# A change to a kernel

A Trainium2 kernel in Tile for eight cores. Each change is traced through the code before it is run; then its result is given, and at the end why.

## The inputs

From the reference program:

~~~python
kernel_name = 'mk_adj_resnorm_d2_adj_r2_97401a'
~~~

The reference program's inputs, by name, type and shape, before any split over the cores:

~~~text
x: bfloat16 [8, 1024, 384]
adj: bfloat16 [8, 1024, 1024]
L0_gnn_Wq: bfloat16 [384, 384]
L0_gnn_Wk: bfloat16 [384, 384]
L0_gnn_Wv: bfloat16 [384, 384]
L0_gnn_bv: bfloat16 [384]
L0_gnn_Wo: bfloat16 [384, 384]
L0_gnn_bo: bfloat16 [384]
L1_gnn_Wq: bfloat16 [384, 384]
L1_gnn_Wk: bfloat16 [384, 384]
L1_gnn_Wv: bfloat16 [384, 384]
L1_gnn_bv: bfloat16 [384]
L1_gnn_Wo: bfloat16 [384, 384]
L1_gnn_bo: bfloat16 [384]
~~~

## The kernel

This version passes the check below.

~~~python
import concourse.bass as bass
from concourse import mybir
from concourse.masks import make_identity
AF = mybir.ActivationFunctionType
OP = mybir.AluOpType
BF = mybir.dt.bfloat16
F32 = mybir.dt.float32
NTOK, D, H = 1024, 384, 12
SCALE = D ** -0.5
EPS = 1e-5
POOL_MUL = (6,)
NP = 14
RANKS = ("core_a", "core_b", "hbm")
def input_shard_spec():
    return {"x": (RANKS, None, None), "adj": (RANKS, None, None)}
def kernel(tc, ins, outs):
    nc = tc.nc
    out = outs[0]
    from contextlib import ExitStack
    with ExitStack() as es:
        cp = es.enter_context(tc.tile_pool(name="const", bufs=1))
        pp = es.enter_context(tc.tile_pool(name="pring", bufs=NP))
        ep = es.enter_context(tc.tile_pool(name="every", bufs=1))
        wp = es.enter_context(tc.tile_pool(name="work", bufs=2))
        ps_s = es.enter_context(tc.tile_pool(name="ps_s", bufs=3, space=bass.MemoryType.PSUM))
        ps_m = es.enter_context(tc.tile_pool(name="ps_m", bufs=1, space=bass.MemoryType.PSUM))
        ps_o = es.enter_context(tc.tile_pool(name="ps_o", bufs=1, space=bass.MemoryType.PSUM))
        xT0 = cp.tile([128, 3, NTOK], BF, name="xT0")
        xT1 = xT0
        xn0 = cp.tile([128, 8, D], BF, name="xn0")
        xn1 = cp.tile([128, 8, D], BF, name="xn1")
        adjT = cp.tile([128, 8, NTOK], BF, name="adjT")
        W = {}
        x = ins["x"]
        adj = ins["adj"]
        for l in range(2):
            for n in ("Wq", "Wk", "Wv", "Wo"):
                W[n, l] = cp.tile([128, 3, D], BF, name=f"{n}{l}")
        def loadw(n, l, lo=0, hi=D):
            nc.sync.dma_start_transpose(out=W[n, l][:, :, lo:hi], in_=ins[f"L{l}_gnn_{n}"][lo:hi, :])
        def loadx(c):
            nc.sync.dma_start_transpose(out=xT0[:, :, c * 512:(c + 1) * 512], in_=x[0, c * 512:(c + 1) * 512, :])
        def loada(c, k0, k1):
            nc.sync.dma_start_transpose(out=adjT[:, k0:k1, c * 512:(c + 1) * 512],
                                        in_=adj[0, c * 512:(c + 1) * 512, k0 * 128:k1 * 128])
        loadw("Wq", 0, 0, 128)
        loadw("Wk", 0, 0, 128)
        loadx(0)
        loada(0, 0, 4)
        loadw("Wv", 0)
        loadx(1)
        loada(0, 4, 8)
        loadw("Wq", 0, 128, 384)
        loadw("Wk", 0, 128, 384)
        loada(1, 0, 8)
        loadw("Wo", 0)
        for n in ("Wq", "Wk", "Wv", "Wo"):
            loadw(n, 1)
        nc.sync.dma_start(out=xn0[:], in_=x[0].rearrange("(a p) d -> p a d", p=128))
        bvt, cpad = {}, {}
        for l in range(2):
            bvt[l] = cp.tile([128, 3], BF, name=f"bv{l}")
            nc.scalar.dma_start(out=bvt[l][:], in_=ins[f"L{l}_gnn_bv"].rearrange("(a p) -> p a", p=128))
        bo = cp.tile([1, 2, D], BF, name="bo")
        for l in range(2):
            nc.scalar.dma_start(out=bo[:, l, :], in_=ins[f"L{l}_gnn_bo"].rearrange("(a p) -> a p", a=1))
        ident = cp.tile([128, 128], BF, name="ident")
        ident2 = cp.tile([128, 128], BF, name="ident2")
        make_identity(nc, ident[:])
        nc.gpsimd.tensor_scalar(ident2[:], ident[:], 2.0, 0.0, OP.mult, OP.add)
        idb = [ident2, ident]
        ones = cp.tile([128, 128], BF, name="ones")
        nc.gpsimd.memset(ones[:], 1.0)
        sel = cp.tile([128, 128], BF, name="sel")
        nc.gpsimd.memset(sel[:], 0.0)
        nc.gpsimd.memset(sel[0:1, :], 1.0)
        half = cp.tile([128, 4], F32, name="half")
        nc.gpsimd.memset(half[:], -0.5)
        for l in range(2):
            cpad[l] = cp.tile([128, D], BF, name=f"cpad{l}")
            nc.gpsimd.memset(cpad[l][:], 0.0)
        qT = cp.tile([128, 3, NTOK], BF, name="qT")
        kT = cp.tile([128, 2, 3, NTOK], BF, name="kT")
        V = cp.tile([128, 2, 8, D], BF, name="V")
        OT = cp.tile([128, 3, NTOK], BF, name="OT")
        E1 = cp.tile([128, 8, NTOK], BF, name="E1")
        E = [adjT, E1]
        mine = xn0
        def on_pe(l, c, g, kt):
            return kt == 0 or (l == 0 and c == 0 and g == 0 and kt < 4)
        def mtile():
            return ps_m.tile([128, 512], F32, name="misc")
        def exp_bias(kt, c, eng):
            cs = slice(c * 512, (c + 1) * 512)
            e1 = wp.tile([128, 512], F32, name="e1")
            nc.scalar.activation(e1[:], adjT[:, kt, cs], AF.Exp)
            eng.tensor_tensor(E[0][:, kt, cs], e1[:], e1[:], OP.mult)
            nc.gpsimd.tensor_copy(E[1][:, kt, cs], e1[:])
        def rowbias(l):
            p = mtile()
            for j in range(3):
                nc.tensor.matmul(p[0:1, 0:D], bvt[l][:, j:j + 1], W["Wo", l][:, j, :], start=(j == 0), stop=(j == 2))
            nc.vector.tensor_tensor(cpad[l][0:1, :], p[0:1, 0:D], bo[0:1, l, :], OP.add)
        def proj(l, xT, wn, g, c, p, act=False):
            for j in range(3):
                nc.tensor.matmul(p, W[wn, l][:, j, g * 128:(g + 1) * 128], xT[:, j, c * 512:(c + 1) * 512],
                                 start=(j == 0), stop=(j == 2))
            if wn == "Wq":
                nc.vector.tensor_scalar_mul(qT[:, g, c * 512:(c + 1) * 512], p, SCALE)
            elif act:
                nc.scalar.copy(kT[:, l, g, c * 512:(c + 1) * 512], p)
            else:
                nc.vector.tensor_copy(kT[:, l, g, c * 512:(c + 1) * 512], p)
        def q_proj(l, xT, g, c):
            proj(l, xT, "Wq", g, c, mtile()[:])
        def k_proj(l, xT, g, c):
            proj(l, xT, "Wk", g, c, mtile()[:])
        def v_proj(l, xT, t):
            p = mtile()
            for j in range(3):
                nc.tensor.matmul(p[:, 0:D], xT[:, j, t * 128:(t + 1) * 128], W["Wv", l][:, j, :],
                                 start=(j == 0), stop=(j == 2))
            nc.vector.tensor_copy(V[:, l, t, :], p[:, 0:D])
        def scores(l, c, g, kt):
            P = pp.tile([128, 4, 512], BF, name="P")
            cs = slice(c * 512, (c + 1) * 512)
            pe = on_pe(l, c, g, kt)
            Ss = []
            for hp in range(2):
                S = ps_s.tile([128, 2, 512], F32, name="S")
                Ss.append(S)
                for i in range(2):
                    r = 32 * (2 * hp + i)
                    nc.tensor.matmul(S[:, i, :], kT[r:r + 32, l, g, kt * 128:(kt + 1) * 128],
                                     qT[r:r + 32, g, cs], start=True, stop=not pe)
            for hp in range(2):
                S = Ss[hp]
                if pe:
                    for i in range(2):
                        nc.tensor.matmul(S[:, i, :], idb[l][:], adjT0[:, cs] if kt == 0 else adjT[:, kt, cs],
                                         start=False, stop=True)
                Ph = P[:, 2 * hp:2 * hp + 2, :]
                nc.scalar.activation(Ph, S[:], AF.Exp)
                if not pe:
                    eng = nc.gpsimd if kt in POOL_MUL else nc.vector
                    eng.tensor_tensor(Ph, Ph, E[l][:, kt, cs].unsqueeze(1).broadcast_to([128, 2, 512]), OP.mult)
            return P
        def av(l, g, kt, P, OZ, half, first, last):
            qs = slice(half * 256, (half + 1) * 256)
            for h in range(4):
                hh = 4 * g + h
                nc.tensor.matmul(OZ[32 * h:32 * h + 32, 0:256], V[:, l, kt, hh * 32:hh * 32 + 32], P[:, h, qs],
                                 start=first, stop=False, skip_group_check=True)
            for h in range(4):
                nc.tensor.matmul(OZ[32 * h:32 * h + 32, 256:512], ones[:, 0:32], P[:, h, qs],
                                 start=False, stop=last, skip_group_check=True)
        def normalize(c, g, half, OZ):
            T1 = wp.tile([128, 256], F32, name="T1")
            R = wp.tile([128, 8], F32, name="R")
            T2 = wp.tile([128, 256], F32, name="T2")
            nc.vector.transpose(T1[:], OZ[:, 256:512])
            nc.vector.reciprocal(R[:], T1[:].rearrange("p (b k) -> p b k", k=32)[:, :, 0])
            nc.vector.transpose(T2[:], R[:].unsqueeze(2).broadcast_to([128, 8, 32]))
            q0 = c * 512 + half * 256
            nc.vector.tensor_tensor(OT[:, g, q0:q0 + 256], OZ[:, 0:256], T2[:], OP.mult)
        KT_AV = [kt for kt in range(8) if kt not in POOL_MUL] + list(POOL_MUL)
        done = {}
        avq = []
        open_ = {}
        closed = set()
        bgq = []
        state = dict(step=0)
        held = {}
        def add_av(l, c, stream):
            for g in range(3):
                if g in stream:
                    avq.extend((l, c, g, kt, (0, 1)) for kt in KT_AV)
                else:
                    avq.extend((l, c, g, kt, (h,)) for h in range(2) for kt in KT_AV)
        def emit_av(cap, lag):
            n = 0
            while avq and n < cap:
                l, c, g, kt, halves = avq[0]
                if (l, c, g, kt) not in done or state["step"] - done[l, c, g, kt][1] < lag:
                    break
                first, last = kt == KT_AV[0], kt == KT_AV[-1]
                if first and n and len(halves) == 1:
                    break
                avq.pop(0)
                P = done[l, c, g, kt][0]
                for h in halves:
                    if first:
                        open_[l, c, g, h] = (ps_m if len(halves) == 2 and h == 1 else ps_o).tile(
                            [128, 512], F32, name="misc" if len(halves) == 2 and h == 1 else "OZ")
                    if len(halves) == 2:
                        held[l, c, g] = not last
                    av(l, g, kt, P, open_[l, c, g, h], h, first, last)
                    n += 1
                    if last:
                        normalize(c, g, h, open_.pop((l, c, g, h)))
                        closed.add((l, c, g, h))
                if last and len(halves) == 1:
                    break
        def emit_bg(k):
            while bgq and k > 0 and bgq[0][0]() and not any(held.values()):
                bgq.pop(0)[1]()
                k -= 1
        def steps(l, c, order, cap=3, lag=2, bg=1):
            for n, (g, kt) in enumerate(order):
                done[l, c, g, kt] = (scores(l, c, g, kt), state["step"])
                state["step"] += 1
                emit_av(cap, lag)
                emit_bg(bg(n) if callable(bg) else bg)
        def chunk_done(l, c):
            return lambda: all((l, c, g, h) in closed for g in range(3) for h in range(2))
        ysb = {}
        def finish_mm(l, tt):
            p = mtile()
            y = p[:, 0:D]
            ts_ = slice(tt * 128, (tt + 1) * 128)
            for g in range(3):
                nc.tensor.matmul(y, OT[:, g, ts_], W["Wo", l][:, g, :], start=(g == 0), stop=False)
            nc.tensor.matmul(y, sel[:], cpad[l][:], start=False, stop=True)
            ys = wp.tile([128, D], F32, name="ys")
            nc.vector.tensor_tensor(ys[:], y, (xn0 if l == 0 else xn1)[:, tt, :], OP.add)
            return ys
        def finish(l, tt, dst):
            ys = finish_mm(l, tt)
            st = wp.tile([128, 6], F32, name="st")
            mv = wp.tile([128, 2], F32, name="mv")
            rs = wp.tile([128, 1], F32, name="rs")
            ve = wp.tile([128, 1], F32, name="ve")
            nc.vector.bn_stats(st[:], ys[:])
            nc.vector.bn_aggr(mv[:], st[:])
            nc.vector.tensor_scalar_add(ve[:], mv[:, 1:2], EPS)
            nc.gpsimd.tensor_tensor(rs[:], ve[:], half[:, 0:1], OP.pow)
            nc.vector.tensor_scalar(dst[:, tt, :], ys[:], mv[:, 0:1], rs[:], OP.subtract, OP.mult)
        def to_xT(tt):
            pb = mtile()[:].bitcast(BF)
            for j in range(3):
                nc.tensor.transpose(pb[:, j * 128:(j + 1) * 128], xn1[:, tt, j * 128:(j + 1) * 128], ident[:])
            nc.vector.tensor_copy(xT1[:, :, tt * 128:(tt + 1) * 128],
                                  pb[:, 0:D].rearrange("p (j k) -> p j k", j=3))
        def close0(c):
            cond = chunk_done(0, c)
            fs = [lambda t=t: finish(0, 4 * c + t, xn1) for t in range(4)]
            fs += [lambda t=t: to_xT(4 * c + t) for t in range(4)]
            fs += [lambda g=g: k_proj(1, xT1, g, c) for g in range(2)]
            fs += [lambda t=t: v_proj(1, xT1, 4 * c + t) for t in range(4)]
            fs += [lambda: k_proj(1, xT1, 2, c)]
            fs += [lambda g=g: q_proj(1, xT1, g, c) for g in range(3)]
            bgq.extend((cond, f) for f in fs)
        coll = {}
        def send(i):
            ev = ep.tile([128, 8, 2 * D], BF, name="every")
            stk = ExitStack()
            cc = stk.enter_context(tc.collective(replica_groups=[list(range(8))], shared_outs=[ev[:]], sems=1))
            (recv,) = cc.sems
            cc.remote_dma_broadcast_einops(ev[:], mine[:, 2 * i:2 * i + 2, :].rearrange("p t d -> p (t d)"),
                                           remote_sem=recv, repeat="R p f -> S p R f")
            coll[i] = (ev, stk, cc, recv)
        def store(i):
            ev, stk, cc, recv = coll.pop(i)
            cc.wait_inc(recv, 16, acquire=[ev[:]])
            stk.close()
            for r in range(8):
                eng = nc.sync if (r % 2 == 0 or i < 2) else nc.scalar
                eng.dma_start(out=out[r, i * 256:(i + 1) * 256, :].rearrange("(t p) d -> p t d", p=128),
                              in_=ev[:, r, :].rearrange("p (t d) -> p t d", t=2))
        ORD0 = [(g, kt) for g in range(3) for kt in range(8)]
        ORD1 = ([(0, kt) for kt in range(4)] + [(1, kt) for kt in range(4)] + [(0, kt) for kt in range(4, 8)]
                + [(1, kt) for kt in range(4, 8)] + [(2, kt) for kt in range(8)])
        always = lambda: True
        adjT0 = adjT[:, 0, :]
        for l in range(2):
            for c in range(2):
                add_av(l, c, () if (l, c) == (1, 0) else (2,))
        with tc.manual_schedule(engines={mybir.EngineType.PE}):
            p0 = ps_s.tile([128, 2, 512], F32, name="S")
            proj(0, xT0, "Wq", 0, 0, p0[:, 0, :])
            proj(0, xT0, "Wk", 0, 0, p0[:, 1, :], act=True)
            for kt in range(4, 8):
                exp_bias(kt, 0, nc.vector)
            bgq.extend((always, f) for f in
                       [lambda: k_proj(0, xT0, 0, 1)] + [lambda t=t: v_proj(0, xT0, t) for t in range(8)])
            for g in (1, 2):
                bgq.append((always, lambda g=g: k_proj(0, xT0, g, 0)))
                bgq.append((always, lambda g=g: q_proj(0, xT0, g, 0)))
                bgq.append((always, lambda g=g: k_proj(0, xT0, g, 1)))
                if g == 1:
                    bgq.extend((always, lambda kt=kt: exp_bias(kt, 0, nc.gpsimd)) for kt in range(1, 4))
            bgq.extend((always, lambda g=g: q_proj(0, xT0, g, 1)) for g in range(3))
            bgq.extend((always, lambda l=l: rowbias(l)) for l in range(2))
            bgq.extend((always, lambda kt=kt: exp_bias(kt, 1, nc.gpsimd)) for kt in range(1, 8))
            steps(0, 0, ORD0, bg=lambda n: 2)
            close0(0)
            steps(0, 1, ORD0, bg=lambda n: 1 + n % 2)
            assert not bgq
            close0(1)
            steps(1, 0, ORD1, bg=lambda n: 3 if n < 8 else 1)
            assert not bgq
            cond = chunk_done(1, 0)
            bgq.extend((cond, lambda t=t: finish(1, t, mine)) for t in range(4))
            bgq.append((cond, lambda: send(0)))
            bgq.extend([(cond, lambda: None)] * 5)
            bgq.append((cond, lambda: store(0)))
            bgq.append((cond, lambda: send(1)))
            steps(1, 1, ORD0)
            emit_bg(99)
            emit_av(99, 0)
            emit_av(99, 0)
            assert not avq and not bgq
            store(1)
            for i in (2, 3):
                finish(1, 2 * i, mine)
                finish(1, 2 * i + 1, mine)
                send(i)
                store(i)
~~~

## The check

Each version is built for the chip and then run in the instruction-level simulator with its race detector on. The run must end, and the outputs must be finite and agree with the reference within bounds. A version can fail by a data race, a semaphore race, a deadlock, NaN or inf, wrong values, a read of memory that it has not written, or a refusal by the build. The simulator fills memory that was never written with NaN and refuses most reads of bytes that still belong to an earlier tile. Tile gives a tile its slot at its first write; tiles of one tag take their slots in the order in which the code first writes them, while other ready work may be reordered; a deadlock over slots is found when the kernel is built. The race detector takes semaphore waits and drains, with what follows from them, as order. Queue order serves between TensorE's matmuls and transposes, except in the row-tile case below; on another engine it does not order a compute instruction's write after an earlier compute instruction's read, whatever the distance. It also counts as data races, when nothing orders them, two engines on one PSUM bank and 32-partition quadrant, reads included; two matmuls from different row tiles of one tiling mode into one bank and quadrant; and two Pool instructions in which different Q7 cores both read or both write the same 16 partitions, the cores being counted from each operand's start partition. A wait on an engine's compute instruction covers its earlier compute instructions. Most reads of SBUF or PSUM bytes last written under another tensor's name are refused, padding included.

## Change 1, to the kernel above

~~~diff
--- before.py
+++ after.py
@@ -8,7 +8,7 @@
 NTOK, D, H = 1024, 384, 12
 SCALE = D ** -0.5
 EPS = 1e-5
-POOL_MUL = (6,)
+POOL_MUL = (4,)
 NP = 14
 RANKS = ("core_a", "core_b", "hbm")
 def input_shard_spec():
@@ -112,16 +112,21 @@
             else:
                 nc.vector.tensor_copy(kT[:, l, g, c * 512:(c + 1) * 512], p)
         def q_proj(l, xT, g, c):
+            provided.add(("q", l, g, c))
             proj(l, xT, "Wq", g, c, mtile()[:])
         def k_proj(l, xT, g, c):
+            provided.add(("k", l, g, c))
             proj(l, xT, "Wk", g, c, mtile()[:])
         def v_proj(l, xT, t):
+            provided.add(("v", l, t))
             p = mtile()
             for j in range(3):
                 nc.tensor.matmul(p[:, 0:D], xT[:, j, t * 128:(t + 1) * 128], W["Wv", l][:, j, :],
                                  start=(j == 0), stop=(j == 2))
             nc.vector.tensor_copy(V[:, l, t, :], p[:, 0:D])
         def scores(l, c, g, kt):
+            need(("k", l, g, kt // 4), "scores")
+            need(("q", l, g, c), "scores")
             P = pp.tile([128, 4, 512], BF, name="P")
             cs = slice(c * 512, (c + 1) * 512)
             pe = on_pe(l, c, g, kt)
@@ -167,7 +172,7 @@
         done = {}
         avq = []
         open_ = {}
-        closed = set()
+        closed = {}
         bgq = []
         state = dict(step=0)
         held = {}
@@ -186,6 +191,10 @@
                 first, last = kt == KT_AV[0], kt == KT_AV[-1]
                 if first and n and len(halves) == 1:
                     break
+                if ("v", l, kt) not in provided:
+                    if lag:
+                        break
+                    need(("v", l, kt), "av")
                 avq.pop(0)
                 P = done[l, c, g, kt][0]
                 for h in halves:
@@ -198,21 +207,29 @@
                     n += 1
                     if last:
                         normalize(c, g, h, open_.pop((l, c, g, h)))
-                        closed.add((l, c, g, h))
+                        closed[l, c, g, h] = state["step"]
                 if last and len(halves) == 1:
                     break
+        provided = set()
+        def need(key, why):
+            while key not in provided:
+                if any(held.values()) or not bgq[0][0](force=True):
+                    emit_av(1, 0)
+                else:
+                    print("forced", key, why, state["step"], bgq[0][2] if len(bgq[0]) > 2 else "")
+                    bgq.pop(0)[1]()
         def emit_bg(k):
             while bgq and k > 0 and bgq[0][0]() and not any(held.values()):
                 bgq.pop(0)[1]()
                 k -= 1
-        def steps(l, c, order, cap=3, lag=2, bg=1):
+        def steps(l, c, order, cap=3, lag=3, bg=1):
             for n, (g, kt) in enumerate(order):
                 done[l, c, g, kt] = (scores(l, c, g, kt), state["step"])
                 state["step"] += 1
                 emit_av(cap, lag)
                 emit_bg(bg(n) if callable(bg) else bg)
         def chunk_done(l, c):
-            return lambda: all((l, c, g, h) in closed for g in range(3) for h in range(2))
+            return lambda force=False: all(closed.get((l, c, g, h), 1 << 30) + (0 if force else 2) <= state["step"] for g in range(3) for h in range(2))
         ysb = {}
         def finish_mm(l, tt):
             p = mtile()
@@ -237,14 +254,19 @@
             nc.vector.tensor_scalar(dst[:, tt, :], ys[:], mv[:, 0:1], rs[:], OP.subtract, OP.mult)
         def to_xT(tt):
             pb = mtile()[:].bitcast(BF)
-            for j in range(3):
-                nc.tensor.transpose(pb[:, j * 128:(j + 1) * 128], xn1[:, tt, j * 128:(j + 1) * 128], ident[:])
-            nc.vector.tensor_copy(xT1[:, :, tt * 128:(tt + 1) * 128],
-                                  pb[:, 0:D].rearrange("p (j k) -> p j k", j=3))
+            for i in range(2):
+                for j in range(3):
+                    nc.tensor.transpose(pb[:, (2 * j + i) * 128:(2 * j + i + 1) * 128],
+                                        xn1[:, tt + i, j * 128:(j + 1) * 128], ident[:])
+            nc.vector.tensor_copy(xT1[:, :, tt * 128:(tt + 2) * 128],
+                                  pb[:, 0:2 * D].rearrange("p (j k) -> p j k", j=3))
         def close0(c):
             cond = chunk_done(0, c)
-            fs = [lambda t=t: finish(0, 4 * c + t, xn1) for t in range(4)]
-            fs += [lambda t=t: to_xT(4 * c + t) for t in range(4)]
+            fs = [lambda t=t: finish(0, 4 * c + t, xn1) for t in range(3)]
+            fs.append(lambda: to_xT(4 * c))
+            fs.append(lambda: finish(0, 4 * c + 3, xn1))
+            fs.append(lambda: None)
+            fs.append(lambda: to_xT(4 * c + 2))
             fs += [lambda g=g: k_proj(1, xT1, g, c) for g in range(2)]
             fs += [lambda t=t: v_proj(1, xT1, 4 * c + t) for t in range(4)]
             fs += [lambda: k_proj(1, xT1, 2, c)]
@@ -270,12 +292,13 @@
         ORD0 = [(g, kt) for g in range(3) for kt in range(8)]
         ORD1 = ([(0, kt) for kt in range(4)] + [(1, kt) for kt in range(4)] + [(0, kt) for kt in range(4, 8)]
                 + [(1, kt) for kt in range(4, 8)] + [(2, kt) for kt in range(8)])
-        always = lambda: True
+        always = lambda force=False: True
         adjT0 = adjT[:, 0, :]
         for l in range(2):
             for c in range(2):
                 add_av(l, c, () if (l, c) == (1, 0) else (2,))
         with tc.manual_schedule(engines={mybir.EngineType.PE}):
+            provided.update([("q", 0, 0, 0), ("k", 0, 0, 0)])
             p0 = ps_s.tile([128, 2, 512], F32, name="S")
             proj(0, xT0, "Wq", 0, 0, p0[:, 0, :])
             proj(0, xT0, "Wk", 0, 0, p0[:, 1, :], act=True)
@@ -294,10 +317,10 @@
             bgq.extend((always, lambda kt=kt: exp_bias(kt, 1, nc.gpsimd)) for kt in range(1, 8))
             steps(0, 0, ORD0, bg=lambda n: 2)
             close0(0)
-            steps(0, 1, ORD0, bg=lambda n: 1 + n % 2)
+            steps(0, 1, ORD0, bg=lambda n: 1)
             assert not bgq
             close0(1)
-            steps(1, 0, ORD1, bg=lambda n: 3 if n < 8 else 1)
+            steps(1, 0, ORD1, bg=lambda n: 1)
             assert not bgq
             cond = chunk_done(1, 0)
             bgq.extend((cond, lambda t=t: finish(1, t, mine)) for t in range(4))
@@ -306,9 +329,10 @@
             bgq.append((cond, lambda: store(0)))
             bgq.append((cond, lambda: send(1)))
             steps(1, 1, ORD0)
+            while avq:
+                emit_av(99, 0)
+            state["step"] += 2
             emit_bg(99)
-            emit_av(99, 0)
-            emit_av(99, 0)
             assert not avq and not bgq
             store(1)
             for i in (2, 3):
~~~

### Trace

1. The hunks in order.
 - `POOL_MUL` 6→4: `KT_AV` becomes 0,1,2,3,5,6,7,4, and the Pool multiplies kt 4.
 - q/k/v projections record keys in `provided`; `scores` calls `need`.
 - `closed` becomes a dict of step numbers.
 - `emit_av` gates on v; `need` pops `bgq` or emits av; lag 2→3.
 - `chunk_done` waits two steps unless forced.
 - `to_xT` puts two token tiles (six transposes) in one `misc` bank; `close0` is reordered around it.
 - `always` takes `force`; two `bg` rates fall to 1.
 - The tail drains `avq` first, then adds 2 to the step.

2. Names and operands. `provided` and `need` are assigned in `kernel` before the first `steps` call, so the closures resolve. Every condition placed in `bgq` is `always` or a `chunk_done` lambda, and both accept `force=True`. The pairs have length 2, so the print takes `""`. The Pool multiply for kt 4 reads P and `E[l][:, 4, cs]`, both in SBUF and 128 partitions from partition 0, so each Q7 core keeps its own 16. `exp_bias(4, 0, nc.vector)` precedes `steps(0, 0, ...)`.

3. `to_xT`. `pb` is 512 fp32 viewed as 1024 bf16; blocks `(2 * j + i) * 128` end at 768, inside the 2 KiB bank. Block j covers columns 256j to 256j+255, tile tt then tt+1, which `"p (j k) -> p j k"` with k=256 returns to `xT1[:, :, tt*128:(tt+2)*128]`. The Trainium skill's PSUM page says a 2-byte transpose writes aligned pairs properly at unit step and even length, and never accumulates; 128 columns at even starts qualify. Input order: `to_xT(4c)` follows finish 4c and 4c+1, and `to_xT(4c+2)` follows finish 4c+3.

4. Do the slower `bg` rates trip an assert? First `bgq` length: 1+8+3+3+3+3+2+7 = 30. `steps(0,0)` takes two per step, so it empties at step 14. The raw kt 1..3 scores are at steps 0..3, while `exp_bias(1..3, 0)` comes at steps 6 and 7, and g=1 kt=1 at step 9. No overtaking. k(0,0,1) arrives at step 0 and is needed at step 4; k/q for g=1 arrive by step 5, needed from 8; g=2 by step 8, needed from 16.

5. AV in `steps(0,0)`, where a P from step d is eligible at step n when d ≤ n-2. Steps 2..5 take kt 0..3, step 6 none, 7 kt 5, 8 kt 6, 9 kt 7 and 4 (h0 closes). Steps 10, 11, 12 do h1. g=1 h0 runs 13 to 17, h1 18 to 20. The stream g=2 runs 21 to 25 and closes with value 26. v0 is provided at step 0, and v7 by step 4, ahead of each use. P slots: P13 is the fourteenth, and P0..P2 were released by step 10's av, before step 14.

6. `close0(0)` holds 3+1+1+1+1+2+4+1+3 = 17 items. The condition needs step ≥ 28, reached in iteration 27. The next chunk follows the same pattern 24 later, so `held` starts at 45. Iterations 27..43 take the 17 items; the first assert holds with one iteration to spare.

7. `steps(1,0)`, iterations 48..71. The (0,1) stream closes at 49 with value 50, so the condition opens at 51. Iterations 51..55 take three finishes, `to_xT(4)` and finish 7. Iteration 56 is (g 0, kt 4), where k(1,0,1) is missing. Can `need` loop for ever or hit an empty queue? `held` is false and `force=True` passes, so it pops the empty lambda, `to_xT(6)`, then `k_proj(1, xT1, 0, 1)`, and stops. Then k(1,1,1) at 56, v4..v7 at 57..60, k(1,2,1) at 61, q at 62..64. k(1,1,1) is needed at 60 and k(1,2,1) at 68. `bgq` is empty by 64, so the second assert holds.

8. The P ring there. `ORD1` gives g=0 kt 4..7 at 56..59. h0 does kt 0..3 at 50..53, kt 5 at 59, kt 6 at 60, kt 7 and 4 at 61; each v is provided by then. h1 begins at 62, after `scores` 62. Live P before it: 48..61, which is 14 of 14. Does PE order then deadlock? `scores` 62 is (1, 6), so `pe` is false: its four matmuls write two S tiles only. The first write of P62 is the later `nc.scalar.activation(Ph, S[:], AF.Exp)`. S has three slots, and earlier S tiles drain into P tiles that already own slots. The next PE work, av h1 of kt 0,1,2, waits on normalize of h0 and older P, not on P62. Those three avs release P48..P50, and the activation proceeds. The ring is full but no cycle closes.

9. Later: h1 frees 3, 3 and 2 at 62..64. g=1 h0 is 65..67, h1 68..70; at 68 the live set is 52..55 and 60..68, 13 tiles. g=2 h0 is 71..73 and h1 74..76, closing with value 77.

10. `steps(1,1)`, 72..95. The condition opens at 78; the 12 items (4 finishes, `send(0)`, 5 empties, `store(0)`, `send(1)`) go at 78..89. AV g=0 is 77..84, g=1 85..92, and the stream starts at 93, so `held` does not block them. All k/q/v of layer 1 are provided. The tail's `while avq` finds every P in `done`, so it ends; `bgq` is empty and `coll[1]` exists for `store(1)`.

11. Does the stream's `misc` tile collide with a `mtile()` on the single `ps_m` slot? `emit_bg` and `need` both test `any(held.values())`, and the only forced pops, at 56, occur with no stream. `emit_av`'s inner `need` is never reached with a missing v at lag 0.

12. Aliases. `xT1` is `xT0`: layer 0 projections end by step 10, long before `to_xT` at 30. q(1,g,0) writes qT chunk 0 while `steps(0,1)` reads chunk 1; q(1,g,1) starts after 47. Cross-engine waits on these tiles come from their tracked accesses.

13. Weighing: asserts hold, `need` terminates, and data order is kept. The riskiest access is P62's slot with 14 live; it closes because P is first written by the activation, which no earlier av awaits. The forecast is a pass.

Verdict before the run: it passes the check (chance of passing: 88 in 100).

### Result

The version passed the check.

## Why change 1 passed

A near version read memory that it had not written, or went out of bounds:

~~~text
concourse.bass_interp.WorkerFailure: Worker process crashed during simulation: 1 (exit code 1), 2 (exit code 1), 3 (exit code 1), 4 (exit code 1), 5 (exit code 1), 6 (exit code 1), 7 (exit code 1), 8 (exit code 1)
Worker 1 raised RuntimeError: Attempt to read data for sbuf tensor kT_169 (id: 29) accessed memory that's uninitialized
(The other workers' errors are in this exception's `raised`, and on stderr.)
~~~

From that version to this one (the hunks that bear on the fault; 4 others are left out):

~~~diff
--- before.py
+++ after.py
@@ -113,8 +113,11 @@
                 nc.vector.tensor_copy(kT[:, l, g, c * 512:(c + 1) * 512], p)
         def q_proj(l, xT, g, c):
+            provided.add(("q", l, g, c))
             proj(l, xT, "Wq", g, c, mtile()[:])
         def k_proj(l, xT, g, c):
+            provided.add(("k", l, g, c))
             proj(l, xT, "Wk", g, c, mtile()[:])
         def v_proj(l, xT, t):
+            provided.add(("v", l, t))
             p = mtile()
             for j in range(3):
@@ -123,4 +126,6 @@
             nc.vector.tensor_copy(V[:, l, t, :], p[:, 0:D])
         def scores(l, c, g, kt):
+            need(("k", l, g, kt // 4), "scores")
+            need(("q", l, g, c), "scores")
             P = pp.tile([128, 4, 512], BF, name="P")
             cs = slice(c * 512, (c + 1) * 512)
@@ -202,4 +211,12 @@
                 if last and len(halves) == 1:
                     break
+        provided = set()
+        def need(key, why):
+            while key not in provided:
+                if any(held.values()) or not bgq[0][0](force=True):
+                    emit_av(1, 0)
+                else:
+                    print("forced", key, why, state["step"], bgq[0][2] if len(bgq[0]) > 2 else "")
+                    bgq.pop(0)[1]()
         def emit_bg(k):
             while bgq and k > 0 and bgq[0][0]() and not any(held.values()):
~~~

The place most easily broken is layer 1's first chunk. With two steps of delay before a chunk's background work and one background item per step, the second half of layer 1's keys for g=0 is queued too late.

In `steps(1, 0, ORD1, bg=lambda n: 1)` the condition for `close0(1)` opens at iteration 51. Iterations 51 to 55 emit three finishes, `to_xT(4)` and `finish` of tile 7. Iteration 56 is (g 0, kt 4), whose matmuls read `kT[r:r + 32, l, g, kt * 128:(kt + 1) * 128]` with l=1, columns 512 to 639. `k_proj(1, xT1, 0, 1)` is still third in `bgq`, behind the empty lambda and `to_xT(6)`.

`need(("k", l, g, kt // 4), "scores")` pops those three before the scores are written out. Without it the queue reaches that projection at iteration 58, after that iteration's scores, so the scores of 56, 57 and 58 are all written out before it. Layer 1 has its own slice of `kT`, so no earlier write covers those bytes, and Tile cannot make a read wait for a write that the code issues later. The near version stopped at a read of `kT_169` as uninitialized. The message names the tensor but not the instruction, so iteration 56 is the likely site. The deciding rule is the message's and the check's: a matmul may not read never-written memory.

On a chip. No chip run of this version is shown, and a pass in the simulator leaves that open.

The trace in hindsight. The forecast was right. Step 7 decided it: it found the missing k(1,0,1) at iteration 56 and the three pops that supply it, which fits the near version's `kT` message. Step 13 ranked the full P ring as riskier; that ring is indeed full, tiles 48 to 61 being 14, and step 8's closing argument holds. One false detail, in step 4: "raw kt 1..3 scores are at steps 0..3"; they are at steps 1 to 3, and kt 0 is at step 0. The conclusion there stands. The other counts recompute: 30 and 17 queue items, closes at 26, 50 and 77, and the last 12 items at 78 to 89. The pass settles the doubts over the asserts, the P ring and the shared `misc` slot.

To carry over. When background projections are slowed or delayed against a fixed order of consumers, count the iteration at which each key slice is projected and at which it is first read. If the projection comes later, look for a line that forces it out first, as `need` does here.
